# A change to a kernel

A Trainium2 kernel in raw Bass. Each change is traced through the code before it is run; then its result is given, and at the end why.

## The inputs

From the reference program:

~~~python
kernel_name = 'mk_adj_preln_d1_adj_256_d006ec'
_drawn_inputs = setup_inputs
def setup_inputs(seed: int = 0):
    np.random.seed(seed)
    _w = jnp.asarray
    def _rec_inputs():
        import jax
        import jax.numpy as jnp
        _gk = jax.random.key(seed)
        x = -0.000929 + 1 * jax.random.normal(jax.random.fold_in(_gk, 1), (8192, 256), jnp.float32)
        _a = jax.random.bernoulli(jax.random.fold_in(_gk, 2), 0.00390625, (8192, 8192))
        _a = jnp.logical_or(_a, jnp.swapaxes(_a, -1, -2))
        _a = jnp.logical_or(_a, jnp.eye(8192, dtype=bool))
        _af = _a.astype(jnp.float32)
        _af = _af * jax.random.uniform(jax.random.fold_in(_gk, 3), (8192, 8192), jnp.float32, 0.05, 1)
        adj = _af
        return x, adj
    x, adj = _rec_inputs()
    def _L0_gnn_setup():
        import jax, jax.numpy as jnp
        import numpy as np
        N = 4096
        IN = 256
        H = 8
        D = 32
        ALPHA = 0.2
        key = jax.random.key(seed)
        ks = jax.random.split(key, 9)
        xav = lambda k, sh: jax.random.normal(k, sh, jnp.float32) * np.float32(np.sqrt(2.0 / (sh[0] + sh[-1])))
        return {'x': jax.random.normal(ks[0], (N, IN), jnp.float32), 'adj_matrix': jax.random.uniform(ks[1], (N, N), jnp.float32), 'W': xav(ks[2], (H * D, IN)), 'We': xav(ks[3], (H, 1)), 'be': jnp.zeros((H,), jnp.float32), 'a_src': xav(ks[4], (H, D)), 'a_dst': xav(ks[5], (H, D)), 'Wr': xav(ks[6], (H * D, IN)), 'br': jnp.zeros((H * D,), jnp.float32)}
    _L0_gnn_all = _L0_gnn_setup()
    _L0_gnn_in = {k: v for k, v in _L0_gnn_all.items() if k in ('W', 'We', 'be', 'a_src', 'a_dst', 'Wr', 'br', )}
    del _L0_gnn_all
    return {
        "x": x,
        "adj": adj,
        "L0_gnn_W": _L0_gnn_in["W"],
        "L0_gnn_We": _L0_gnn_in["We"],
        "L0_gnn_be": _L0_gnn_in["be"],
        "L0_gnn_a_src": _L0_gnn_in["a_src"],
        "L0_gnn_a_dst": _L0_gnn_in["a_dst"],
        "L0_gnn_Wr": _L0_gnn_in["Wr"],
        "L0_gnn_br": _L0_gnn_in["br"],
    }
def setup_inputs(seed=0):
    import zlib
    import numpy as np
    out = dict(_drawn_inputs(seed))
    spreads = {'L0_gnn_be': (0.0, 0.8), 'L0_gnn_br': (0.0, 0.1)}
    factors = {'L0_gnn_We': 4.996, 'L0_gnn_a_src': 3.188}
    for name, (base, spread) in spreads.items():
        noise = np.random.default_rng([zlib.crc32(name.encode()), seed]).standard_normal(out[name].shape)
        drawn = base * np.exp(spread * noise) if base else spread * noise
        out[name] = jnp.asarray(drawn.astype(out[name].dtype))
    for name, factor in factors.items():
        out[name] = (out[name] * factor).astype(out[name].dtype)
    return out
~~~

## The kernel

This version passes the check below. Parts that the changes do not touch are left out, as marked.

~~~python
import concourse.bass as bass
from concourse import mybir
from contextlib import ExitStack
F32 = mybir.dt.float32
BF16 = mybir.dt.bfloat16
I32 = mybir.dt.int32
ALU = mybir.AluOpType
ACT = mybir.ActivationFunctionType
AX = mybir.AxisListType
RMAX = bass.bass_isa.ReduceOp.max
P = 128
N, C = 8192, 256
H, D = 8, 32
CK = C // P
SLOPE = 0.2
RATIO = SLOPE / (1.0 - SLOPE)
EPS = 1e-5
T = N // P
XL = 8
IB = 1024
NIB = N // IB
NI = IB // P
JT = 2
JC = JT * P
NQ = N // JC
SLOTS = 4
RAW = 2
HALVES = 4 * JT
PR = 8
U = H
HW = D + 3
# ... lines 32 to 38 stand in the diff
    ctx = ExitStack()
    with ctx:
        def sb(name, shape, dt=F32):
            return ctx.enter_context(nc.sbuf_tensor(name, shape, dt))
# ... lines 43 to 48 stand in the diff
        pen = sb("pen", [P, NI, JC], BF16)
        adjT = sb("adjT", [P, 2, 2, JT, IB])
        ps = sb("ps", [P, PR, JT, IB])
        srow = sb("srow", [P, H, IB])
        table = sb("table", [P, SLOTS, JT, HX])
        resid = sb("resid", [P, NI, C])
# ... lines 55 to 60 stand in the diff
        eye = sb("eye", [P, P])
        zeros = sb("zeros", [P, 512], BF16)
        minus_eye = sb("minus_eye", [P, P])
        eye_bf = sb("eye_bf", [P, P], BF16)
        w_mag = sb("w_mag", [P, H])
        w_scale = sb("w_scale", [P, H])
        w_over = sb("w_over", [P, H])
        w_neg = sb("w_neg", [P, H], I32)
# ... lines 69 to 80 stand in the diff
        def part(n):
            used[0] += n
            assert used[0] <= H * IB
            return pool[:, used[0] - n:used[0]]
        wsb = part(2 * CK * C).rearrange("p (m o k) -> p m o k", m=2, o=CK)
        amat = part(CK * 2 * H).rearrange("p (o m) -> p o m", o=CK)
        acol = part(CK * 2).rearrange("p (o m) -> p o m", o=CK)
        wall = part(CK * (2 * C + 2 * H)).rearrange("p (k n) -> p k n", k=CK)
        br_all = part(C)
        w_all = part(H)
        w_abs = part(H)
        w_col = part(1)
        w_col_abs = part(1)
        w_col_mag = part(1)
        w_col_inv = part(1)
        w_col_over = part(1)
        stats = part(T * 6).rearrange("p (t s) -> p t s", s=6)
        mv = part(T * 2).rearrange("p (t s) -> p t s", s=2)
        rstd = part(T)
        nmr = part(T)
        xn = part(2 * C).rearrange("p (s c) -> p s c", s=2)
        xb = part(2 * C).rearrange("p (s c) -> p s c", s=2)
        hnT = part(2 * CK * P).rearrange("p (s k i) -> p s k i", s=2, k=CK)
# ... lines 104 to 109 stand in the diff
        NUM = [banks[0:HB], banks[HB:2 * HB]]
        DEN = banks[2 * HB:3 * HB]
        TB = banks[6:8]
        flip, projA, projB = banks[0:2], banks[2:4], banks[4:6]
# ... lines 114 to 119 stand in the diff
        x_here = [sem(f"x_here{g}") for g in range(XL)]
        amat_ready = sem("amat_ready")
        wsgn_step = sem("wsgn_step")
        wT_done = sem("wT_done")
# ... lines 124 to 131 left out
        flip_done = sem("flip_done")
        hnT_ready = sem("hnT_ready")
        proj_done = sem("proj_done")
        proj_read = sem("proj_read")
# ... lines 136 to 141 stand in the diff
        smax_spread = sem("smax_spread")
        shift_step = sem("shift_step")
        shift_ready = sem("shift_ready")
        adj_here = [sem(f"adj_here{s}") for s in range(RAW)]
# ... lines 146 to 149 left out
        kept = sem("kept")
        srow_here = [sem(f"srow_here{h}") for h in range(H)]
# ... lines 152 to 155 left out
        p_free = sem("p_free")
        sums_kept = sem("sums_kept")
        sums_turned = sem("sums_turned")
        rsum_ready = sem("rsum_ready")
# ... lines 160 to 166 stand in the diff
            sp.dma_start(wsb[:, 0], W.rearrange("(o p) k -> p o k", p=P)).then_inc(w_here, 16)
            sp.dma_start(wsb[:, 1], Wr.rearrange("(o p) k -> p o k", p=P)).then_inc(w_here, 16)
            sp.dma_start(acol[:, :, 0], a_dst.rearrange("(o g) d -> (g d) o", o=CK),
                         allow_slow_non_contiguous=True).then_inc(small_here, 16)
            sp.dma_start(acol[:, :, 1], a_src.rearrange("(o g) d -> (g d) o", o=CK),
                         allow_slow_non_contiguous=True).then_inc(small_here, 16)
            sp.dma_start(w_all[:, :], We.rearrange("h a -> a h").partition_broadcast(P)).then_inc(small_here, 16)
            sp.dma_start(w_col[0:H, :], We).then_inc(small_here, 16)
            sp.dma_start(be_all[:, :], be.partition_broadcast(P)).then_inc(small_here, 16)
            sp.dma_start(br_all[:, :], br.partition_broadcast(P)).then_inc(small_here, 16)
            for g in range(XL):
                n = T // XL
                sp.dma_start(xs[:, g * n:(g + 1) * n, :],
                             x[g * n * P:(g + 1) * n * P, :].rearrange("(t p) c -> p t c", p=P)).then_inc(x_here[g], 16)
            with sp.Fori(0, T // 2) as it:
                for k in range(2):
# ... lines 183 to 191 stand in the diff
                             .rearrange("(n p) j -> p n j", p=P)).then_inc(adj_here[s % RAW], 16)
            def load_table(jq, q, s):
                sp.wait_ge(step_free, q + 1)
                sp.dma_start(table[:, s], table_dram[bass.ds(jq * JC, JC), :]
                             .rearrange("(n p) c -> p n c", p=P)).then_inc(table_here[s], 16)
            with sp.Fori(0, NIB) as ib:
                with sp.Fori(0, NQ // SLOTS) as it:
                    for s in range(SLOTS):
                        load_adj(ib, it * SLOTS + s, ib * NQ + it * SLOTS + s, s)
                        load_table(it * SLOTS + s, ib * NQ + it * SLOTS + s, s)
            load_adj(0, 0, NIB * NQ, 0)
            sp.wait_ge(adj_here[0], (NIB * NQ // RAW + 1) * 16)
# ... lines 204 to 209 stand in the diff
            gp.memset(zeros[:, :], 0.0).then_inc(consts_ready, 1)
            gp.memset(minus_eye[:, :], 0.0).then_inc(eye_zero, 1)
# ... lines 212 to 217 stand in the diff
                                 pattern=[[-1, P]], channel_multiplier=1).then_inc(consts_ready, 1)
            for g in range(XL):
                gp.wait_ge(x_here[g], 16)
            gp.wait_ge(small_here, 16 * 6)
            with gp.Fori(0, T // 2) as it:
                for k in range(2):
                    t = it * 2 + k
                    gp.wait_ge(proj_read, t + 1)
                    gp.tensor_tensor(xb[:, k, :], xs[:, bass.ds(t, 1), :].rearrange("p a c -> p (a c)"),
# ... lines 227 to 234 stand in the diff
                nc.scalar.activation(wall[:, k, C + 2 * H:], flip[1][:, k * C:(k + 1) * C], ACT.Copy)
                nc.scalar.activation(wall[:, k, C:C + 2 * H], projA[0][:, k * 2 * H:(k + 1) * 2 * H],
                                     ACT.Copy).then_inc(wT_kept, 1)
            act.wait_ge(rstd_done, 1)
            nc.scalar.activation(rstd[:, :], nmr[:, :], ACT.Sqrt).then_inc(rstd_done, 1)
            act.wait_ge(norm_ready, 1)
            def normal(t, k):
                act.wait_ge(xn_free, t + 1)
                act.wait_ge(norm_ready, 1)
                if isinstance(t, int):
                    row, r, m = xs[:, t, :], rstd[:, t:t + 1], nmr[:, t:t + 1]
                else:
# ... lines 247 to 252 stand in the diff
                nc.scalar.activation(hnT[:, k], flip[k][:, 0:C].rearrange("p (k i) -> p k i", k=CK),
                                     ACT.Copy).then_inc(hnT_ready, 1)
            def factor(t, k):
                act.wait_ge(t_ready, t + 1)
                nc.scalar.activation(et[:, k, :], tt[:, k, :], ACT.Exp).then_inc(et_ready, 1)
            normal(0, 0)
            normal(1, 1)
            flipped(0, 0)
            with act.Fori(0, T // 2 - 1) as it:
# ... lines 262 to 272 stand in the diff
                act.dma_start(srow[:, h:h + 1, :], ssrc_dram[h:h + 1, bass.ds(ib * IB, IB)].partition_broadcast(P))\
                   .then_inc(srow_here[h], 16)
# ... lines 275 to 282 stand in the diff
                load_srow(0, h)
            load_resid(0)
            act.wait_ge(shift_ready, 1)
            def keep(q, a, n):
                sign, j, half = n // (2 * JT), n // 2 % JT, n % 2
                act.wait_ge(tb_filled, q * HALVES + n + 1 + RAW * HALVES)
                nc.scalar.activation(adjT[:, a, sign, j, half * 512:half * 512 + 512], TB[n % 2][:, :],
                                     ACT.Copy).then_inc(kept, 1)
            def exp(q, h):
                act.wait_ge(sum_ready, q * U + h + 1)
                nc.scalar.activation(ps[:, h], ps[:, h], ACT.Exp, bias=shift[:, h:h + 1],
                                     scale=w_scale[:, h:h + 1]).then_inc(p_ready, 1)
            def keep_sums(ib):
                act.wait_ge(p_free, (ib + 1) * (NQ * U) + PR)
                for n, bank in enumerate(NUM[0] + NUM[1] + DEN):
                    ins = nc.scalar.activation(sums[:, n // HB, n % HB * 512:(n % HB + 1) * 512], bank[:, :],
                                               ACT.Copy)
                ins.then_inc(sums_kept, 1)
# ... lines 301 to 315 left out
            with act.Fori(0, NIB - 1) as ib:
                with act.Fori(1, last) as it:
                    group(ib, it)
                group(ib, last, end=True)
                group(ib + 1, 0, before=ib)
                store_result(ib)
                load_resid(ib + 1)
            with act.Fori(1, last) as it:
                group(NIB - 1, it)
# ... lines 325 to 330 stand in the diff
            dve.sem_inc(proj_read, 2)
# ... lines 332 to 340 stand in the diff
            for o in range(CK):
                for g in range(P // D):
                    for m in range(2):
                        h = o * (P // D) + g
                        ins = v.tensor_copy(amat[g * D:(g + 1) * D, o, m * H + h:m * H + h + 1],
                                            acol[g * D:(g + 1) * D, o, m:m + 1])
            ins.then_inc(amat_ready, 1)
            v.tensor_scalar(w_neg[:, :], w_all[:, :], 0.0, None, ALU.is_lt)
            v.scalar_tensor_tensor(w_col_abs[0:H, :], w_col[0:H, :], -1.0, w_col[0:H, :], ALU.mult, ALU.max)
            v.scalar_tensor_tensor(w_abs[:, :], w_all[:, :], -1.0, w_all[:, :], ALU.mult, ALU.max)\
# ... lines 351 to 353 left out
            v.tensor_scalar(w_mag[:, :], w_abs[:, :], TINY, None, ALU.max).then_inc(wsgn_step, 1)
# ... lines 355 to 357 left out
            v.reciprocal(w_abs[:, :], w_mag[:, :]).then_inc(wsgn_step, 1)
            dve.wait_ge(wsgn_step, 3)
            v.tensor_scalar(w_col_over[0:H, :], w_col_inv[0:H, :], -1.0, None, ALU.mult)
            v.tensor_scalar(w_over[:, :], w_abs[:, :], -1.0, None, ALU.mult).then_inc(wsgn_step, 1)
            dve.wait_ge(wsgn_step, 4)
            for t in range(T):
                if t % (T // XL) == 0:
                    dve.wait_ge(x_here[t // (T // XL)], 16)
                v.bn_stats(stats[:, t, :], xs[:, t, :]).then_inc(stat_done, 1)
            for t in range(T):
                dve.wait_ge(stat_done, t + 1)
                v.bn_aggr(mv[:, t, :], stats[:, t, :]).then_inc(aggr_done, 1)
            dve.wait_ge(aggr_done, T)
            v.tensor_scalar(nmr[:, :], mv[:, :, 1], EPS, None, ALU.add).then_inc(rstd_done, 1)
            dve.wait_ge(rstd_done, 2)
            v.reciprocal(rstd[:, :], rstd[:, :]).then_inc(rstd_done, 1)
            dve.wait_ge(rstd_done, 3)
# ... lines 375 to 385 stand in the diff
                v.tensor_tensor(rs[:, k, :], projB[k][:, 0:C], xb[:, k, :], ALU.add)
                dve.wait_ge(t_ready, t + 1)
                v.tensor_tensor(tab[:, k, H * HW:], tt[:, k, :], w_over[:, :], ALU.mult)
            def heads(t, k):
# ... lines 390 to 396 stand in the diff
            dve.wait_ge(tab_zero, 1)
            rest(0, 0)
            with dve.Fori(0, T // 2 - 1) as it:
                heads(it * 2, 0)
                rest(it * 2 + 1, 1)
                heads(it * 2 + 1, 1)
                rest(it * 2 + 2, 0)
            heads(T - 2, 0)
# ... lines 405 to 416 stand in the diff
            dve.wait_ge(shift_step, 3)
            v.tensor_scalar(shift[:, :], high[:, :], -1.0, None, ALU.mult).then_inc(shift_ready, 1)
            which = [v.value_load(w_neg[0:1, h:h + 1], min_val=0, max_val=1) for h in range(H)]
            def penalise(q, s):
                dve.wait_ge(adj_here[s % RAW], q * (16 // RAW) + 16 - (s % RAW) * (16 // RAW))
                if not (isinstance(q, int) and q == 0):
                    dve.wait_ge(tb_filled, q * HALVES + RAW * HALVES)
                v.tensor_scalar(pen[:, :, :], raw[:, s % RAW], 0.0, -BIG, ALU.is_le, ALU.mult).then_inc(pen_ready, 1)
            def signed(s, h):
                return adjT[:, s % 2, bass.ds(which[h], 1)].rearrange("p a j i -> p (a j) i")
            def maximum(q, s, h):
                dve.wait_ge(p_free, q * U + h + 1)
                for j in range(JT):
                    ins = v.scalar_tensor_tensor(
                        ps[:, h, j], srow[:, h, :], table[:, s, j, H * HW + h:H * HW + h + 1],
                        adjT[:, s % 2, bass.ds(which[h], 1), j, :].rearrange("p a i -> p (a i)"), ALU.add, ALU.max)
                ins.then_inc(max_ready, 1)
            def exponent(q, s, h):
                dve.wait_ge(max_ready, q * U + h + 1)
                v.scalar_tensor_tensor(ps[:, h], signed(s, h), RATIO, ps[:, h], ALU.mult, ALU.add)\
                 .then_inc(sum_ready, 1)
            def finish(ib):
                dve.wait_ge(sums_turned, ib + 1)
                dve.wait_ge(range_step, ib * 3 + 3)
                for b in range(HB):
                    n = NI // HB * H
                    den = DEN[b][:, :].rearrange("p (n g x) -> p n x g", n=NI // HB, g=G)[:, :, 0:H // G, :]
                    v.reciprocal(rsum[:, b * n:(b + 1) * n].rearrange("p (n r g) -> p n r g", r=H // G, g=G), den)\
                     .then_inc(rsum_ready, 1)
                dve.wait_ge(out_done, ib * 16 + 16)
                dve.wait_ge(rsum_ready, (ib + 1) * HB)
                for k, bank in enumerate(NUM[0] + NUM[1]):
                    rows = result[:, 2 * k:2 * k + 2, :].rearrange("p n (r g d) -> p (n r) g d", g=G, d=D)
                    acc = bank[:, :].rearrange("p (m g d) -> p m g d", g=G, d=D)
                    over = rsum[:, k * 2 * H:(k + 1) * 2 * H].rearrange("p (m g) -> p m g", g=G)
                    for g in (0, 2):
                        v.tensor_tensor(rows[:, :, g:g + 2, :], acc[:, :, g:g + 2, :],
                                        over[:, :, (g + 2) % G:(g + 2) % G + 2].unsqueeze(3)
                                        .to_broadcast([P, 4, 2, D]), ALU.mult).then_inc(scaled, 1)
                v.tensor_scalar(inlo[:, :], rsum[:, :], HI, None, ALU.is_le).then_inc(range_step, 1)
                dve.wait_ge(range_step, ib * 3 + 4)
                v.scalar_tensor_tensor(inrange[:, :], rsum[:, :], LO, inlo[:, :], ALU.is_ge, ALU.mult)\
                 .then_inc(range_step, 1)
                dve.wait_ge(range_step, ib * 3 + 5)
                v.tensor_tensor(fine[:, :], fine[:, :], inrange[:, :], ALU.mult).then_inc(range_step, 1)
                dve.wait_ge(scaled, (ib + 2) * 4 * HB)
                dve.wait_ge(resid_here, (ib + 1) * 16)
                v.tensor_tensor(result[:, :, :], result[:, :, :], resid[:, :, :], ALU.add).then_inc(result_ready, 1)
            def group(ib, it, start=False, first=False, finishing=None):
                for s in range(SLOTS):
                    q = ib * NQ + it * SLOTS + s
                    dve.wait_ge(table_here[s], q * (16 // SLOTS) + (16 - s * (16 // SLOTS)))
                    for h in range(H):
                        if h == 0:
                            dve.wait_ge(kept, (q + 2) * HALVES)
                        if first and s == 0:
                            dve.wait_ge(srow_here[h], ib * 16 + 16)
# ... lines 474 to 480 left out
                    if finishing is not None and s == 0:
                        finish(finishing)
            penalise(0, 0)
            group(0, 0, start=True, first=True)
            with dve.Fori(0, NIB - 1) as ib:
                with dve.Fori(1, NQ // SLOTS) as it:
                    group(ib, it)
                group(ib + 1, 0, first=True, finishing=ib)
            with dve.Fori(1, NQ // SLOTS) as it:
# ... lines 490 to 495 stand in the diff
            pe.sem_inc(xn_free, 2)
            pe.sem_inc(step_free, SLOTS - 1)
            pe.sem_inc(tb_filled, RAW * HALVES)
            pe.sem_inc(kept, HALVES)
            pe.sem_inc(p_free, PR)
# ... lines 501 to 508 left out
            for k in range(CK):
                for o in range(CK):
                    ins = mm(projA[0][:, k * 2 * H:(k + 1) * 2 * H], wsb[:, 0, o, k * P:(k + 1) * P],
                             amat[:, o, :], start=(o == 0), stop=(o == CK - 1))
            ins.then_inc(wT_done, 1)
            pe.wait_ge(wT_kept, CK)
            def flip_x(t, k):
                pe.wait_ge(xn_ready, t + 1)
                for c in range(CK):
                    ins = nc.tensor.transpose(flip[k][:, c * P:(c + 1) * P], xn[:, k, c * P:(c + 1) * P], eye[:, :])
                ins.then_inc(flip_done, 1)
            def project(t, k):
                pe.wait_ge(hnT_ready, t + 1)
                pe.sem_inc(xn_free, 1)
                pe.wait_ge(proj_read, t + 1)
# ... lines 524 to 529 left out
                for c in range(CK):
                    ins = mm(projB[k][0:H, C:C + P], wall[:, c, C + H:C + 2 * H], hnT[:, k, c, :],
                             start=(c == 0), stop=(c == CK - 1))
                ins.then_inc(proj_done, 1)
# ... lines 534 to 539 left out
            project(T - 2, 0)
            project(T - 1, 1)
            def flip_half(q, s, n):
                sign, j, half = n // (2 * JT), n // 2 % JT, n % 2
                pe.wait_ge(kept, q * HALVES + n + 7)
                bank = TB[n % 2]
                for c in range(4):
                    at = slice(c * P, (c + 1) * P)
                    mm(bank[:, at], pen[:, half * 4 + c, j * P:(j + 1) * P], eye_bf[:, :],
                       start=True, stop=False, skip_group_check=True)
# ... lines 550 to 563 stand in the diff
                        for h in range(H):
                            if h == 0:
                                pe.wait_ge(pen_ready, q + 2)
                            for n in range(2 * h, min(2 * h + 2, HALVES)):
                                flip_half(q + 1, s + 1, n)
                            if h % 2:
                                pe.wait_ge(p_ready, q * U + h + 1)
                                for j in range(JT):
                                    for b in range(HB):
                                        at = slice(b * 512, (b + 1) * 512)
                                        for m in (h - 1, h):
                                            g = m % G * D
                                            mm(NUM[m // G][b][g:g + D, :], table[:, s, j, m * HW:m * HW + D],
                                               ps[:, m, j, at], start=False, stop=False, skip_group_check=True)
                                        for m in (h - 1, h):
                                            g = (m + 2) % G * D
                                            c = m * HW + D + (1 - m // G)
                                            ins = mm(DEN[b][g:g + 2, :], table[:, s, j, c:c + 2],
                                                     ps[:, m, j, at], start=False, stop=False, skip_group_check=True)
                                ins.then_inc(p_free, 2)
# ... lines 584 to 599 stand in the diff
    import numpy as _np
    import concourse.bacc as _bacc
    from concourse import mybir as _mybir
    from concourse.bass_utils import run_bass_kernel_spmd as _run
    nc = _bacc.Bacc("TRN2", target_bir_lowering=False, num_devices=1)
    arrays, args = {}, []
    for name in _INS:
        a = _np.ascontiguousarray(inputs[name])
        arrays[f"in_{name}_dram"] = a
        args.append(nc.dram_tensor(f"in_{name}_dram", a.shape, _mybir.dt.from_np(a.dtype), kind="ExternalInput").ap())
# ... lines 610 to 615 left out
~~~

## The check

Each version is built for the chip and then run in the instruction-level simulator with its race detector on. The run must end, and the outputs must be finite and agree with the reference within bounds. A version can fail by a data race, a semaphore race, a deadlock, NaN or inf, wrong values, a read of memory that it has not written, or a refusal by the build. The simulator fills memory that was never written with NaN and refuses most reads of bytes that still belong to an earlier tile. The race detector takes semaphore waits and drains, with what follows from them, as order. Queue order serves between TensorE's matmuls and transposes, except in the row-tile case below; on another engine it does not order a compute instruction's write after an earlier compute instruction's read, whatever the distance. It also counts as data races, when nothing orders them, two engines on one PSUM bank and 32-partition quadrant, reads included; two matmuls from different row tiles of one tiling mode into one bank and quadrant; and two Pool instructions in which different Q7 cores both read or both write the same 16 partitions, the cores being counted from each operand's start partition. A wait on an engine's compute instruction covers its earlier compute instructions. Most reads of SBUF or PSUM bytes last written under another tensor's name are refused, padding included.

## Change 1, to the kernel above

~~~diff
--- before.py
+++ after.py
@@ -32,7 +32,8 @@
 HX = H * HW + H
 BIG = 2.0 ** 100
 TINY = 2.0 ** -70
-LO, HI = 1e-30, 1e25
+LO, HI = 1e-30, 1e18
+T_TOP, T_DEEP = 20.0, 80.0
 HB = IB // 512
 G = P // D
 def gat_layer(nc, x, adj, W, We, be, a_src, a_dst, Wr, br, out):
@@ -43,6 +44,7 @@
         def sem(name):
             return ctx.enter_context(nc.semaphore(name))
         table_dram = nc.dram_tensor("table_dram", [N, HX], F32).ap()
+        plain_dram = nc.dram_tensor("plain_dram", [N, C], F32).ap()
         resid_dram = nc.dram_tensor("resid_dram", [N, C], F32).ap()
         ssrc_dram = nc.dram_tensor("ssrc_dram", [H, N], F32).ap()
         raw = sb("raw", [P, RAW, NI, JC])
@@ -55,6 +57,11 @@
         result = sb("result", [P, NI, C])
         sums = sb("sums", [P, H // G + 1, IB])
         rsum = sb("rsum", [P, NI * H])
+        worst = sb("worst", [P, 1])
+        again = sb("again", [P, 1])
+        again_all = sb("again_all", [P, 1])
+        again_flag = sb("again_flag", [P, 1], I32)
+        unit_col = sb("unit_col", [P, 3])
         inlo = sb("inlo", [P, NI * H])
         inrange = sb("inrange", [P, NI * H])
         fine = sb("fine", [P, NI * H])
@@ -69,12 +76,17 @@
         be_all = sb("be_all", [P, H])
         tmax = sb("tmax", [P, H])
         smin = sb("smin", [P, H])
-        ends = sb("ends", [P, 2 * H])
-        ends_all = sb("ends_all", [P, 2 * H])
+        tmin = sb("tmin", [P, H])
+        ends = sb("ends", [P, 3 * H])
+        ends_all = sb("ends_all", [P, 3 * H])
         slope_t = sb("slope_t", [P, H])
         low = sb("low", [P, H])
         high = sb("high", [P, H])
         shift = sb("shift", [P, H])
+        rowmax = ps[:, 0:H // JT, :, :].rearrange("p s j i -> p (s j) i")
+        top = ps[:, H // JT:2 * H // JT, :, :].rearrange("p s j i -> p (s j) i")
+        plain = table[:, 1, :, :]
+        edge = resid[:, :, :].rearrange("p n c -> p (n c)").rearrange("p (j i) -> p j i", j=JT)
         xs = ps[:, :, :, :].rearrange("p s j i -> p (s j i)").rearrange("p (t c) -> p t c", c=C)
         pool = srow[:, :, :].rearrange("p h i -> p (h i)")
         used = [0]
@@ -104,6 +116,7 @@
         tt = part(2 * H).rearrange("p (s h) -> p s h", s=2)
         et = part(2 * H).rearrange("p (s h) -> p s h", s=2)
         tab = part(2 * HX).rearrange("p (s n) -> p s n", s=2)
+        hp = part(2 * (C + 2 * H)).rearrange("p (s c) -> p s c", s=2)
         rs = part(2 * C).rearrange("p (s c) -> p s c", s=2)
         ssT = part(2 * P).rearrange("p (s c) -> p s c", s=2)
         banks = [ctx.enter_context(nc.psum_tensor(f"bank{i}", [P, 512], F32)) for i in range(8)]
@@ -114,6 +127,7 @@
         consts_ready = sem("consts_ready")
         eye_zero = sem("eye_zero")
         amat_zero = sem("amat_zero")
+        unit_zero = sem("unit_zero")
         tab_zero = sem("tab_zero")
         w_here = sem("w_here")
         small_here = sem("small_here")
@@ -136,6 +150,8 @@
         t_ready = sem("t_ready")
         et_ready = sem("et_ready")
         tab_ready = sem("tab_ready")
+        hp_ready = sem("hp_ready")
+        hp_stored = sem("hp_stored")
         stored = sem("stored")
         smax_step = sem("smax_step")
         smax_ready = sem("smax_ready")
@@ -160,7 +176,33 @@
         scaled = sem("scaled")
         result_ready = sem("result_ready")
         range_step = sem("range_step")
+        fine_step = sem("fine_step")
         out_done = sem("out_done")
+        again_ready = sem("again_ready")
+        again_spread = sem("again_spread")
+        flag_ready = sem("flag_ready")
+        fast_done = sem("fast_done")
+        exact_adj = sem("exact_adj")
+        exact_table = sem("exact_table")
+        exact_plain = sem("exact_plain")
+        exact_used = sem("exact_used")
+        exact_pen = sem("exact_pen")
+        rowmax_step = sem("rowmax_step")
+        rowmax_ready = sem("rowmax_ready")
+        rowmax_spread = sem("rowmax_spread")
+        top_step = sem("top_step")
+        edge_step = sem("edge_step")
+        edge_ready = sem("edge_ready")
+        edge_p = sem("edge_p")
+        edge_free = sem("edge_free")
+        LAST = NIB * NQ + 1
+        def exact_count(ib, sweep, jq):
+            return ib * (2 * NQ) + sweep * NQ + jq
+        def if_again(eng, exact_pass):
+            eng.wait_ge(flag_ready, 1)
+            flag = eng.value_load(again_flag[0:1, 0:1], min_val=0, max_val=1)
+            with eng.If(flag == 1):
+                exact_pass()
         block = ctx.enter_context(nc.Block())
         @block.sync
         def _(sp):
@@ -183,9 +225,12 @@
                     t = it * 2 + k
                     sp.wait_ge(tab_ready, t + 1)
                     sp.dma_start(table_dram[bass.ds(t * P, P), :], tab[:, k, :]).then_inc(stored, 16)
+                    sp.wait_ge(hp_ready, t + 1)
+                    sp.dma_start(plain_dram[bass.ds(t * P, P), :], hp[:, k, 0:C]).then_inc(hp_stored, 16)
                     sp.dma_start(resid_dram[bass.ds(t * P, P), :], rs[:, k, :]).then_inc(stored, 16)
                     sp.dma_start(ssrc_dram[:, bass.ds(t * P, P)], ssT[0:H, k, :]).then_inc(stored, 16)
             sp.wait_ge(stored, 16 * 3 * T + 16)
+            sp.wait_ge(hp_stored, 16 * T + 32)
             def load_adj(ib, jq, q, s):
                 sp.wait_ge(tb_filled, (q + 1) * HALVES)
                 sp.dma_start(raw[:, s % RAW], adj[bass.ds(ib * IB, IB), bass.ds(jq * JC, JC)]
@@ -204,6 +249,22 @@
             for h in range(H):
                 sp.wait_ge(srow_here[h], (NIB + 1) * 16)
             sp.wait_ge(out_done, 16 * NIB + 16)
+            sp.sem_inc(fast_done, 1)
+            def exact_pass():
+                sp.wait_ge(fast_done, 1)
+                sp.sem_inc(exact_used, 1)
+                with sp.Fori(0, NIB) as ib:
+                    with sp.Fori(0, 2) as sweep:
+                        with sp.Fori(0, NQ) as jq:
+                            sp.wait_ge(exact_used, (ib * 2 + sweep) * NQ + jq + 1)
+                            sp.dma_start(raw[:, 0], adj[bass.ds(ib * IB, IB), bass.ds(jq * JC, JC)]
+                                         .rearrange("(n p) j -> p n j", p=P)).then_inc(exact_adj, 16)
+                            sp.dma_start(table[:, 0], table_dram[bass.ds(jq * JC, JC), :]
+                                         .rearrange("(n p) c -> p n c", p=P)).then_inc(exact_table, 16)
+                            sp.dma_start(plain[:, :, 0:C], plain_dram[bass.ds(jq * JC, JC), :]
+                                         .rearrange("(n p) c -> p n c", p=P)).then_inc(exact_plain, 16)
+                sp.wait_ge(out_done, 16 * 2 * NIB + 16)
+            if_again(sp, exact_pass)
         @block.gpsimd
         def _(gp):
             gp.memset(eye[:, :], 0.0).then_inc(eye_zero, 1)
@@ -212,6 +273,9 @@
             gp.memset(eye_bf[:, :], 0.0).then_inc(eye_zero, 1)
             gp.memset(amat[:, :, :], 0.0).then_inc(amat_zero, 1)
             gp.memset(tab[:, :, :], 0.0).then_inc(tab_zero, 1)
+            gp.memset(unit_col[:, :], 0.0).then_inc(unit_zero, 1)
+            gp.wait_ge(unit_zero, 1)
+            gp.memset(unit_col[:, 1:2], 1.0).then_inc(unit_zero, 1)
             gp.wait_ge(eye_zero, 3)
             for m, one in ((eye, 1.0), (minus_eye, -1.0), (eye_bf, 1.0)):
                 gp.affine_select(out=m[:, :], in_=m[:, :], compare_op=ALU.not_equal, fill=one, base=0,
@@ -227,8 +291,19 @@
                                      br_all[:, :], ALU.add).then_inc(xb_ready, 1)
             gp.wait_ge(smax_ready, 1)
             gp.partition_all_reduce(ends_all[:, :], ends[:, :], P, RMAX).then_inc(smax_spread, 1)
+            gp.wait_ge(again_ready, 1)
+            gp.partition_all_reduce(again_all[:, :], again[:, :], P, RMAX).then_inc(again_spread, 1)
+            def exact_pass():
+                gp.wait_ge(fast_done, 1)
+                with gp.Fori(0, NIB) as ib:
+                    gp.wait_ge(rowmax_ready, ib + 1)
+                    gp.sem_inc(rowmax_spread, 1)
+                    for h in range(H):
+                        gp.partition_all_reduce(top[:, h, :], rowmax[:, h, :], P, RMAX).then_inc(rowmax_spread, 1)
+            if_again(gp, exact_pass)
         @block.scalar
         def _(act):
+            act.sem_inc(hp_stored, 32)
             act.wait_ge(wT_done, 1)
             for k in range(CK):
                 nc.scalar.activation(wall[:, k, 0:C], flip[0][:, k * C:(k + 1) * C], ACT.Copy)
@@ -247,6 +322,11 @@
                     row = xs[:, bass.ds(t, 1), :].rearrange("p a c -> p (a c)")
                     r, m = rstd[:, bass.ds(t, 1)], nmr[:, bass.ds(t, 1)]
                 nc.scalar.activation(xn[:, k, :], row, ACT.Relu, bias=m, scale=r).then_inc(xn_ready, 1)
+            def keep_h(t, k):
+                act.wait_ge(proj_read, t + 1)
+                act.wait_ge(proj_done, t + 1)
+                act.wait_ge(hp_stored, 16 * t + 16)
+                nc.scalar.activation(hp[:, k, :], projA[k][:, 0:C + 2 * H], ACT.Copy).then_inc(hp_ready, 1)
             def flipped(t, k):
                 act.wait_ge(proj_read, t + 1)
                 act.wait_ge(flip_done, t + 1)
@@ -262,11 +342,15 @@
                 for k in range(2):
                     normal(it * 2 + k + 2, k)
                     flipped(it * 2 + k + 1, 1 - k)
+                    keep_h(it * 2 + k, k)
                     factor(it * 2 + k, k)
             flipped(T - 1, 1)
+            keep_h(T - 2, 0)
             factor(T - 2, 0)
+            keep_h(T - 1, 1)
             factor(T - 1, 1)
             act.wait_ge(stored, 16 * 3 * T + 16)
+            act.wait_ge(hp_stored, 16 * T + 32)
             act.wait_ge(xn_ready, T)
             act.wait_ge(xb_ready, T)
             def load_srow(ib, h):
@@ -275,8 +359,8 @@
             def load_resid(ib):
                 act.dma_start(resid[:, :, :], resid_dram[bass.ds(ib * IB, IB), :]
                               .rearrange("(n p) c -> p n c", p=P)).then_inc(resid_here, 16)
-            def store_result(ib):
-                act.wait_ge(result_ready, ib + 1)
+            def store_result(ib, before=0):
+                act.wait_ge(result_ready, ib + (before + 1))
                 act.dma_start(out[bass.ds(ib * IB, IB), :].rearrange("(n p) c -> p n c", p=P),
                               result[:, :, :]).then_inc(out_done, 16)
             for h in range(H):
@@ -325,6 +409,27 @@
             group(NIB - 1, last, end=True)
             keep_sums(NIB - 1)
             store_result(NIB - 1)
+            def exact_pass():
+                act.wait_ge(fast_done, 1)
+                with act.Fori(0, NIB) as ib:
+                    for h in range(H):
+                        act.wait_ge(srow_here[h], ib * 16 + (NIB + 1) * 16)
+                        load_srow(ib, h)
+                    with act.Fori(0, NQ) as jq:
+                        for n in range(HALVES):
+                            keep(exact_count(ib, 0, jq) + LAST, 0, n)
+                    with act.Fori(0, NQ) as jq:
+                        for n in range(HALVES):
+                            keep(exact_count(ib, 1, jq) + LAST, 0, n)
+                        for h in range(H):
+                            for j in range(JT):
+                                act.wait_ge(edge_ready, (ib * NQ + jq) * (U * JT) + h * JT + j + 1)
+                                nc.scalar.activation(edge[:, j, :], edge[:, j, :], ACT.Exp,
+                                                     scale=w_mag[:, h:h + 1]).then_inc(edge_p, 1)
+                    keep_sums(ib + NIB)
+                    load_resid(ib)
+                    store_result(ib, before=NIB)
+            if_again(act, exact_pass)
         @block.vector
         def _(dve):
             v = nc.vector
@@ -332,9 +437,9 @@
             dve.sem_inc(scaled, 4 * HB)
             dve.sem_inc(stored, 16)
             dve.sem_inc(out_done, 16)
-            dve.sem_inc(range_step, 3)
             v.memset(fine[:, :], 1.0)
             v.memset(tmax[:, :], -3.0e38)
+            v.memset(tmin[:, :], 3.0e38)
             v.memset(smin[:, :], 3.0e38).then_inc(smax_step, 1)
             dve.wait_ge(small_here, 16 * 6)
             dve.wait_ge(amat_zero, 1)
@@ -375,11 +480,12 @@
             v.scalar_tensor_tensor(nmr[:, :], mv[:, :, 0], -1.0, rstd[:, :], ALU.mult, ALU.mult)\
              .then_inc(norm_ready, 1)
             def rest(t, k):
-                dve.wait_ge(proj_done, t + 1)
-                v.tensor_tensor(tt[:, k, :], projA[k][:, C:C + H], be_all[:, :], ALU.add).then_inc(t_ready, 1)
+                dve.wait_ge(hp_ready, t + 1)
+                v.tensor_tensor(tt[:, k, :], hp[:, k, C:C + H], be_all[:, :], ALU.add).then_inc(t_ready, 1)
                 dve.wait_ge(smax_step, t + 1)
-                v.tensor_tensor(smin[:, :], projA[k][:, C + H:C + 2 * H], smin[:, :], ALU.min)
-                v.tensor_tensor(tmax[:, :], projA[k][:, C:C + H], tmax[:, :], ALU.max).then_inc(smax_step, 1)
+                v.tensor_tensor(smin[:, :], hp[:, k, C + H:C + 2 * H], smin[:, :], ALU.min)
+                v.tensor_tensor(tmin[:, :], hp[:, k, C:C + H], tmin[:, :], ALU.min)
+                v.tensor_tensor(tmax[:, :], hp[:, k, C:C + H], tmax[:, :], ALU.max).then_inc(smax_step, 1)
                 dve.wait_ge(stored, 48 * t + 16)
                 v.tensor_scalar(ssT[0:H, k, :], projB[k][0:H, C:C + P], w_col_over[0:H, :], None, ALU.mult)
                 dve.wait_ge(xb_ready, t + 1)
@@ -390,7 +496,7 @@
                 dve.wait_ge(et_ready, t + 1)
                 rows = tab[:, k, 0:H * HW].rearrange("p (h d) -> p h d", h=H)
                 v.tensor_copy(rows[:, :, D + 1], et[:, k, :])
-                v.tensor_tensor(rows[:, :, 0:D], projA[k][:, 0:C].rearrange("p (h d) -> p h d", h=H),
+                v.tensor_tensor(rows[:, :, 0:D], hp[:, k, 0:C].rearrange("p (h d) -> p h d", h=H),
                                 et[:, k, :].unsqueeze(2).to_broadcast([P, H, D]), ALU.mult).then_inc(tab_ready, 1)
                 dve.wait_ge(tab_ready, t + 1)
                 dve.sem_inc(proj_read, 1)
@@ -405,12 +511,17 @@
             rest(T - 1, 1)
             heads(T - 1, 1)
             dve.wait_ge(smax_step, T + 1)
-            v.tensor_scalar(ends[:, H:], smin[:, :], -1.0, None, ALU.mult)
+            v.tensor_scalar(ends[:, H:2 * H], smin[:, :], -1.0, None, ALU.mult)
+            v.scalar_tensor_tensor(ends[:, 2 * H:], tmin[:, :], -1.0, be_all[:, :], ALU.mult, ALU.subtract)
             v.tensor_tensor(ends[:, 0:H], tmax[:, :], be_all[:, :], ALU.add).then_inc(smax_ready, 1)
             dve.wait_ge(smax_spread, 1)
             v.tensor_scalar(slope_t[:, :], ends_all[:, 0:H], SLOPE, None, ALU.mult).then_inc(shift_step, 1)
+            v.tensor_scalar(inlo[:, 0:H], ends_all[:, 0:H], T_TOP, None, ALU.is_le).then_inc(fine_step, 1)
+            dve.wait_ge(fine_step, 1)
+            v.scalar_tensor_tensor(fine[:, 0:H], ends_all[:, 2 * H:], T_DEEP, inlo[:, 0:H], ALU.is_le, ALU.mult)\
+             .then_inc(range_step, 3)
             dve.wait_ge(shift_step, 1)
-            v.scalar_tensor_tensor(low[:, :], ends_all[:, H:], 1.0 - SLOPE, slope_t[:, :], ALU.mult, ALU.add)\
+            v.scalar_tensor_tensor(low[:, :], ends_all[:, H:2 * H], 1.0 - SLOPE, slope_t[:, :], ALU.mult, ALU.add)\
              .then_inc(shift_step, 1)
             dve.wait_ge(shift_step, 2)
             v.tensor_tensor(high[:, :], low[:, :], ends_all[:, 0:H], ALU.max).then_inc(shift_step, 1)
@@ -490,6 +601,67 @@
                 group(NIB - 1, it)
             exponent(NIB * NQ - 1, SLOTS - 1, U - 1)
             finish(NIB - 1)
+            dve.wait_ge(range_step, NIB * 3 + 3)
+            v.tensor_reduce(worst[:, :], fine[:, :], AX.X, ALU.min).then_inc(fine_step, 1)
+            dve.wait_ge(fine_step, 2)
+            v.tensor_scalar(again[:, :], worst[:, :], 0.5, None, ALU.is_lt).then_inc(again_ready, 1)
+            dve.wait_ge(again_spread, 1)
+            v.tensor_copy(again_flag[:, :], again_all[:, :]).then_inc(flag_ready, 1)
+            def exact_pass():
+                dve.wait_ge(fast_done, 1)
+                def mask(n):
+                    dve.wait_ge(exact_adj, n * 16 + 16)
+                    v.tensor_scalar(pen[:, :, :], raw[:, 0], 0.0, -BIG, ALU.is_le, ALU.mult).then_inc(exact_pen, 1)
+                    dve.wait_ge(exact_table, n * 16 + 16)
+                    dve.wait_ge(exact_plain, n * 16 + 16)
+                    dve.wait_ge(kept, (n + (LAST + 2)) * HALVES)
+                def adj_of(h, j):
+                    return adjT[:, 0, bass.ds(which[h], 1), j, :].rearrange("p a i -> p (a i)")
+                def t_over(h, j):
+                    return table[:, 0, j, H * HW + h:H * HW + h + 1]
+                with dve.Fori(0, NIB) as ib:
+                    dve.wait_ge(result_ready, ib + NIB)
+                    v.memset(rowmax[:, :, :], -3.0e38).then_inc(rowmax_step, H)
+                    with dve.Fori(0, NQ) as jq:
+                        mask(exact_count(ib, 0, jq))
+                        for j in range(JT):
+                            for h in range(H):
+                                dve.wait_ge(rowmax_step, (ib * (NQ * JT + 1) + jq * JT) * H + j * H + h + 1)
+                                v.scalar_tensor_tensor(rowmax[:, h, :], adj_of(h, j), t_over(h, j), rowmax[:, h, :],
+                                                       ALU.subtract, ALU.max).then_inc(rowmax_step, 1)
+                        dve.wait_ge(rowmax_step, (ib * (NQ * JT + 1) + jq * JT) * H + (JT + 1) * H)
+                        dve.sem_inc(exact_used, 1)
+                    dve.sem_inc(rowmax_ready, 1)
+                    for h in range(H):
+                        dve.wait_ge(rowmax_spread, ib * (H + 1) + h + 2)
+                        dve.wait_ge(srow_here[h], ib * 16 + (NIB + 2) * 16)
+                        v.tensor_tensor(rowmax[:, h, :], top[:, h, :], srow[:, h, :], ALU.subtract).then_inc(top_step, 1)
+                        dve.wait_ge(top_step, ib * (3 * H + 1) + h * 3 + 1)
+                        v.scalar_tensor_tensor(rowmax[:, h, :], rowmax[:, h, :], SLOPE, rowmax[:, h, :],
+                                               ALU.mult, ALU.max).then_inc(top_step, 1)
+                        dve.wait_ge(top_step, ib * (3 * H + 1) + h * 3 + 2)
+                        v.scalar_tensor_tensor(top[:, h, :], top[:, h, :], -BIG / 2, rowmax[:, h, :],
+                                               ALU.is_gt, ALU.mult).then_inc(top_step, 1)
+                    dve.wait_ge(top_step, ib * (3 * H + 1) + 3 * H)
+                    dve.sem_inc(top_step, 1)
+                    with dve.Fori(0, NQ) as jq:
+                        mask(exact_count(ib, 1, jq))
+                        for h in range(H):
+                            for j in range(JT):
+                                u = (ib * NQ + jq) * (U * JT) + (h * JT + j)
+                                dve.wait_ge(edge_free, u + 1)
+                                v.scalar_tensor_tensor(edge[:, j, :], adj_of(h, j), t_over(h, j), srow[:, h, :],
+                                                       ALU.subtract, ALU.subtract).then_inc(edge_step, 1)
+                                dve.wait_ge(edge_step, u * 2 + 1)
+                                v.scalar_tensor_tensor(edge[:, j, :], edge[:, j, :], SLOPE, edge[:, j, :],
+                                                       ALU.mult, ALU.max).then_inc(edge_step, 1)
+                                dve.wait_ge(edge_step, u * 2 + 2)
+                                v.tensor_tensor(edge[:, j, :], edge[:, j, :], top[:, h, :], ALU.subtract)\
+                                 .then_inc(edge_ready, 1)
+                        dve.wait_ge(edge_free, (ib * NQ + jq) * (U * JT) + (U * JT + JT))
+                        dve.sem_inc(exact_used, 1)
+                    finish(ib + NIB)
+            if_again(dve, exact_pass)
         @block.tensor
         def _(pe):
             mm = nc.tensor.matmul
@@ -550,14 +722,27 @@
                     ins = mm(bank[:, at], raw[:, s % RAW, half * 4 + c, j * P:(j + 1) * P],
                              (minus_eye if sign else eye)[:, :], start=False, stop=True, skip_group_check=True)
                 ins.then_inc(tb_filled, 1)
+            def clear_sums(ib):
+                pe.wait_ge(scaled, (ib + 1) * 4 * HB)
+                for bank in NUM[0] + NUM[1] + DEN:
+                    mm(bank[:, :], zeros[:, 0:P], zeros[:, :], start=True, stop=False, skip_group_check=True)
+            def turn_sums(ib):
+                pe.wait_ge(sums_kept, ib + 1)
+                for n in range(NI):
+                    bank = (NUM[0] + NUM[1])[n // 2]
+                    for r in range(H // G):
+                        nc.tensor.transpose(bank[:, n % 2 * C + r * P:n % 2 * C + (r + 1) * P],
+                                            sums[:, r, n * P:(n + 1) * P], eye[:, :])
+                    b = n // (NI // HB)
+                    ins = nc.tensor.transpose(DEN[b][:, n % (NI // HB) * P:(n % (NI // HB) + 1) * P],
+                                              sums[:, H // G, n * P:(n + 1) * P], eye[:, :])
+                ins.then_inc(sums_turned, 1)
             pe.wait_ge(tab_ready, T)
             pe.wait_ge(pen_ready, 1)
             for n in range(HALVES):
                 flip_half(0, 0, n)
             with pe.Fori(0, NIB) as ib:
-                pe.wait_ge(scaled, (ib + 1) * 4 * HB)
-                for bank in NUM[0] + NUM[1] + DEN:
-                    mm(bank[:, :], zeros[:, 0:P], zeros[:, :], start=True, stop=False, skip_group_check=True)
+                clear_sums(ib)
                 with pe.Fori(0, NQ // SLOTS) as it:
                     for s in range(SLOTS):
                         q = ib * NQ + it * SLOTS + s
@@ -584,16 +769,37 @@
                             if h == 1:
                                 pe.wait_ge(p_free, q * U + PR)
                                 pe.sem_inc(step_free, 1)
-                pe.wait_ge(sums_kept, ib + 1)
-                for n in range(NI):
-                    bank = (NUM[0] + NUM[1])[n // 2]
-                    for r in range(H // G):
-                        nc.tensor.transpose(bank[:, n % 2 * C + r * P:n % 2 * C + (r + 1) * P],
-                                            sums[:, r, n * P:(n + 1) * P], eye[:, :])
-                    b = n // (NI // HB)
-                    ins = nc.tensor.transpose(DEN[b][:, n % (NI // HB) * P:(n % (NI // HB) + 1) * P],
-                                              sums[:, H // G, n * P:(n + 1) * P], eye[:, :])
-                ins.then_inc(sums_turned, 1)
+                turn_sums(ib)
+            def exact_pass():
+                pe.wait_ge(fast_done, 1)
+                pe.sem_inc(edge_free, JT)
+                with pe.Fori(0, NIB) as ib:
+                    clear_sums(ib + NIB)
+                    with pe.Fori(0, NQ) as jq:
+                        pe.wait_ge(exact_pen, exact_count(ib, 0, jq) + 1)
+                        for n in range(HALVES):
+                            flip_half(exact_count(ib, 0, jq) + LAST, 0, n)
+                    with pe.Fori(0, NQ) as jq:
+                        pe.wait_ge(exact_pen, exact_count(ib, 1, jq) + 1)
+                        for n in range(HALVES):
+                            flip_half(exact_count(ib, 1, jq) + LAST, 0, n)
+                        for m in range(H):
+                            for j in range(JT):
+                                pe.wait_ge(edge_p, (ib * NQ + jq) * (U * JT) + m * JT + j + 1)
+                                for b in range(HB):
+                                    at = slice(b * 512, (b + 1) * 512)
+                                    g = m % G * D
+                                    mm(NUM[m // G][b][g:g + D, :], plain[:, j, m * D:(m + 1) * D],
+                                       edge[:, j, at], start=False, stop=False, skip_group_check=True)
+                                    g = (m + 2) % G * D
+                                    c = 1 - m // G
+                                    ins = mm(DEN[b][g:g + 2, :], unit_col[:, c:c + 2],
+                                             edge[:, j, at], start=False, stop=False, skip_group_check=True)
+                                ins.then_inc(edge_free, 1)
+                            pe.wait_ge(edge_free, (ib * NQ + jq) * (U * JT) + m * JT + 2 * JT)
+                            pe.sem_inc(p_free, 1)
+                    turn_sums(ib + NIB)
+            if_again(pe, exact_pass)
 _INS = ['x', 'adj', 'L0_gnn_W', 'L0_gnn_We', 'L0_gnn_be', 'L0_gnn_a_src', 'L0_gnn_a_dst', 'L0_gnn_Wr', 'L0_gnn_br']
 _OUTS = [((N, C), 'float32')]
 def kernel(**inputs):
~~~

### Trace

1. Inventory, in diff order.
- Constants: HI drops to 1e18; T_TOP and T_DEEP are new.
- `plain_dram` is a new DRAM tensor.
- New small SBUF tiles: worst, again, again_all, again_flag, unit_col, tmin; `ends` grows to 3H.
- Views: rowmax and top over ps, plain over table slot 1, edge over resid.
- `hp` (2 slots of 272 floats) joins the pool inside srow.
- About twenty semaphores, `LAST`, `exact_count`, `if_again`.
- SP stores hp to plain_dram with `hp_stored`, then has an exact pass.
- GpSimd fills unit_col and runs all-reduces.
- ACT: `keep_h` copies projA to hp; exact pass with keep, Exp, sums.
- DVE reads hp instead of projA, computes the flag, runs an exact pass.
- PE: clear and turn code becomes functions; exact pass.

2. Space. Pool floats: wsb 1024, amat and acol 36, wall 1056, br 256, small weights 21, stats 384, mv 128, rstd and nmr 128, xn, xb and hnT 1536, tt and et 32, tab 576, hp 544, rs 512, ssT 256. The sum is 6489, under 8192. SBUF holds roughly 194 KB of the about 212,800 usable bytes. `plain[:, :, 0:C]` takes 256 of HX = 288 columns. All fit.

3. Is projA[k][:, 0:C+2H] fully written before `keep_h`? The old code read columns 0:C, C:C+H and C+H:C+2H after proj_done, so those 272 columns are produced; the copy waits `proj_done, t + 1`. DVE now reads projA through hp after `hp_ready, t + 1`. `heads(t)` releases proj_read, and it depends on hp_ready through rest(t), so PE cannot overwrite projA before the copy.

4. DVE reads of hp against ACT's overwrite. `keep_h(t)` waits `proj_read, t + 1`. With the initial 2, that means t-1 heads are finished, through tile t-2, the last user of slot k. Closed for DVE.

5. The DMA's read of hp. ACT starts with `act.sem_inc(hp_stored, 32)`; `keep_h(t)` waits `hp_stored, 16 * t + 16`. Net of the seed this asks for 16(t-1) DMA increments, the total of stores 0 to t-2. Can store t-1 already be in flight? At t = 0 and 1 the seed alone meets the waits of 16 and 32. At t = 2 the threshold is 48: seed 32 plus store 0's 16. ACT's order before `keep_h(2, 0)` is keep_h(1), factor(1), normal(4), flipped(3, 1). The last waits `proj_read, t + 1` = 4, so heads(0) and heads(1) are done and tab_ready is 2. SP may therefore have issued store 1 from `hp[:, 1, 0:C]`, since hp_ready is also 2.

6. Does something make SP wait for hp store 0 before issuing hp store 1? SP's loop waits `tab_ready, t + 1` and `hp_ready, t + 1` only. DVE's rest(1) waits `stored, 48 * t + 16` = 64, which counts the tab, resid and ssrc stores of tile 0, on another semaphore. The hp store was issued between them, yet the Trainium skill's DMA page says completion is not FIFO per issuing engine and that two DMAs in flight on one semaphore can fill each other's count. So at t = 2, part of store 0 plus part of store 1 can bring hp_stored to 48, and ACT may overwrite hp slot 0 while store 0 still reads it.

7. A middle trip, t = 30: threshold 496, seed 32, so 464 = 29 stores (0 to 28). flipped(31) has waited proj_read 32, hence heads(29), so store 29 may be issued beside store 28. The same ambiguity holds; at t = 63 stores 61 and 62 are the pair. The old pattern differs: `stored` 48t+16 with seed 16 demands everything issued through tile t-1, and store t cannot be issued yet, so no later increment can help. The final `16 * T + 32` is likewise a full total. The fault lies in the new per-tile wait.

8. Flag path. Three range_step increments now ride the `fine[:, 0:H]` instruction, replacing the seed of 3; finish(0) waits 3. Finish adds three each time, so `NIB * 3 + 3` matches. The reduction over fine, `again`, all-reduce and flag copy are each waited. SP increments fast_done after out_done reaches 144.

9. Exact pass, flips. Seeds are tb_filled 16 and kept 8; LAST = 257 tiles were flipped in the fast pass. keep waits tb_filled (257+n)*8 + half + 17, the mask waits kept (n+259)*8: both are exact totals if ACT kept the last extra tile, whose lines are left out. Exact raw and table loads follow exact_used, which DVE raises only after its reads and PE's, so each exact DMA semaphore has one transfer in flight.

10. Rowmax: memset gives 8, then 16 per jq; the waits 1..8 and 9..16 and the closing 24 agree. Spread counts 9 per block; top_step counts 25. srow reload for block ib+1 comes after store_result waits for that block's finish.

11. Edge: seed 2, `edge_free` u+1 means unit u-2 is consumed; PE's closing wait adds 2m+4, right. p_free gains 8 per jq, so keep_sums(ib+NIB) meets (ib+9)*NQ*8+8. resid is reloaded only after that wait, and finish consumes it before the next edge write. unit_col columns (1,0) or (0,1) match the fast DEN layout; its memsets precede smax_spread on GpSimd, which DVE awaits.

12. Weighing. The exact pass arithmetic and counts hold as printed. The hp_stored wait is reached in the preamble on every run, from t = 2, with two unordered DMAs able to satisfy it. The forecast is a semaphore race on hp_stored; the overwrite of hp under a running DMA is the data race behind it, second in rank.

Verdict before the run: it fails with a semaphore race (chance of passing: 12 in 100).

### Result

The version passed the check.

## Why change 1 passed

A near version failed with a data race:

~~~text
PsumBankConflict: PSUM bank conflict (core 0): Activation READ(bank2) and the earlier DVE READ(bank2) both use PSUM bank 2, partitions 0-31, and nothing orders them: the earlier instruction is DVE instruction #165 and engine Activation is only synchronized with DVE instructions through #162.
Prior Instruction I-2532 : DVE TensorTensor out=[dt.float32@tmax_set:[[8, 128], [1, 8]]] in=[dt.float32@bank2_set+256:[[512, 128], [1, 8]], dt.float32@tmax_set:[[8, 128], [1, 8]]] op=AluOpType.max  update:S[smax_step]++1
[cut]
~~~

From that version to this one (the hunks that bear on the fault; 2 others are left out):

~~~diff
--- before.py
+++ after.py
@@ -324,7 +324,8 @@
                 nc.scalar.activation(xn[:, k, :], row, ACT.Relu, bias=m, scale=r).then_inc(xn_ready, 1)
             def keep_h(t, k):
+                act.wait_ge(proj_read, t + 1)
                 act.wait_ge(proj_done, t + 1)
                 act.wait_ge(hp_stored, 16 * t + 16)
-                nc.scalar.activation(hp[:, k, :], projA[k][:, 0:C], ACT.Copy).then_inc(hp_ready, 1)
+                nc.scalar.activation(hp[:, k, :], projA[k][:, 0:C + 2 * H], ACT.Copy).then_inc(hp_ready, 1)
             def flipped(t, k):
                 act.wait_ge(proj_read, t + 1)
@@ -342,11 +343,11 @@
                     normal(it * 2 + k + 2, k)
                     flipped(it * 2 + k + 1, 1 - k)
+                    keep_h(it * 2 + k, k)
                     factor(it * 2 + k, k)
-                    keep_h(it * 2 + k, k)
             flipped(T - 1, 1)
+            keep_h(T - 2, 0)
             factor(T - 2, 0)
-            keep_h(T - 2, 0)
+            keep_h(T - 1, 1)
             factor(T - 1, 1)
-            keep_h(T - 1, 1)
             act.wait_ge(stored, 16 * 3 * T + 16)
             act.wait_ge(hp_stored, 16 * T + 32)
@@ -480,10 +481,10 @@
              .then_inc(norm_ready, 1)
             def rest(t, k):
-                dve.wait_ge(proj_done, t + 1)
-                v.tensor_tensor(tt[:, k, :], projA[k][:, C:C + H], be_all[:, :], ALU.add).then_inc(t_ready, 1)
+                dve.wait_ge(hp_ready, t + 1)
+                v.tensor_tensor(tt[:, k, :], hp[:, k, C:C + H], be_all[:, :], ALU.add).then_inc(t_ready, 1)
                 dve.wait_ge(smax_step, t + 1)
-                v.tensor_tensor(smin[:, :], projA[k][:, C + H:C + 2 * H], smin[:, :], ALU.min)
-                v.tensor_tensor(tmin[:, :], projA[k][:, C:C + H], tmin[:, :], ALU.min)
-                v.tensor_tensor(tmax[:, :], projA[k][:, C:C + H], tmax[:, :], ALU.max).then_inc(smax_step, 1)
+                v.tensor_tensor(smin[:, :], hp[:, k, C + H:C + 2 * H], smin[:, :], ALU.min)
+                v.tensor_tensor(tmin[:, :], hp[:, k, C:C + H], tmin[:, :], ALU.min)
+                v.tensor_tensor(tmax[:, :], hp[:, k, C:C + H], tmax[:, :], ALU.max).then_inc(smax_step, 1)
                 dve.wait_ge(stored, 48 * t + 16)
                 v.tensor_scalar(ssT[0:H, k, :], projB[k][0:H, C:C + P], w_col_over[0:H, :], None, ALU.mult)
@@ -496,8 +497,7 @@
                 rows = tab[:, k, 0:H * HW].rearrange("p (h d) -> p h d", h=H)
                 v.tensor_copy(rows[:, :, D + 1], et[:, k, :])
-                v.tensor_tensor(rows[:, :, 0:D], projA[k][:, 0:C].rearrange("p (h d) -> p h d", h=H),
+                v.tensor_tensor(rows[:, :, 0:D], hp[:, k, 0:C].rearrange("p (h d) -> p h d", h=H),
                                 et[:, k, :].unsqueeze(2).to_broadcast([P, H, D]), ALU.mult).then_inc(tab_ready, 1)
                 dve.wait_ge(tab_ready, t + 1)
-                dve.wait_ge(hp_ready, t + 1)
                 dve.sem_inc(proj_read, 1)
             dve.wait_ge(tab_zero, 1)
~~~

The near message names ACT and DVE reading `bank2` together. There `keep_h` copied `projA[k][:, 0:C]` while `rest` read the same bank for `tt`, `smin`, `tmin` and `tmax`. ACT was synchronized only through DVE #162, likely the `tt` add that raises `t_ready`, on which `factor` waits before `keep_h`. The named `tmax` read is #165. The message and the PSUM page agree that reads against reads conflict.

Here ACT alone reads projA after `proj_done`, and `rest` begins with `dve.wait_ge(hp_ready, t + 1)` and reads `hp`. `heads` reads `hp` too, so `proj_read`, raised after it, still frees the bank for PE. `keep_h` now precedes `factor`; the old order would close a cycle through `t_ready` and `hp_ready` (not run).

The `hp_stored` wait also holds. Store t is issued after `tab_ready, t + 1`, hence after `rest(t)` passed `stored, 48 * t + 16`: seed 16 plus all three counted stores of each tile through t-1. The resid store of t-1 spans 128 partitions, so all 16 engines, and follows hp store t-1 on the same queue. By the DMA page, its increments land only after every earlier write of that engine, hp store t-1's increments included.

On a chip. No chip run of this version is shown, and a pass in the simulator leaves that open.

The trace in hindsight. Step 6 went wrong, and steps 7 and 12 rest on it. It quoted `stored, 48 * t + 16` for rest(1), 64, and set it aside because it "counts the tab, resid and ssrc stores of tile 0, on another semaphore". It assumed without checking that another semaphore can say nothing about the hp store. The printed SP order is tab, hp, resid, ssrc, all on one queue. The DMA page's rule on strongly ordered increments, with k = 16 for the 128-partition hp and resid stores, makes the full 64 prove that hp store 0 ended before hp store 1 is issued. So at `keep_h(2, 0)` the 48 can be met only with store 0 complete; the same holds at t = 30 and 63.

Step 6 cited the page's warning that completion is not FIFO, but that warning concerns an earlier DMA on engines the later one does not use. Step 3 followed the projA hand-over but did not ask whether ACT and DVE could share the bank; its own facts answer that.

To carry over. When a change adds a DMA with its own semaphore between counted DMAs on one queue, check whether a full wait on a later DMA that uses all of its engines already proves it complete before calling two transfers ambiguous. When a second engine starts reading a PSUM bank, check for order against every other reader of that bank.
